# A change to a kernel

A Trainium2 kernel in raw Bass. Each change is traced through the code before it is run; then its result is given, and at the end why.

## The inputs

From the reference program:

~~~python
kernel_name = 'mk_flamingo_gated_d4_seqx_r4_c39a11'
~~~

The reference program's inputs, by name, type and shape:

~~~text
x: float32 [2, 1024, 256]
ctx_1024: float32 [2, 77, 256]
g_xattn: float32 [4]
g_ffn: float32 [4]
L0_ffn_w_gate: float32 [704, 256]
L0_ffn_w_up: float32 [704, 256]
L0_ffn_w_down: float32 [256, 704]
L1_xattn_Wq: float32 [256, 256]
L1_xattn_bq: float32 [256]
L1_xattn_Wk: float32 [256, 256]
L1_xattn_bk: float32 [256]
L1_xattn_Wv: float32 [256, 256]
L1_xattn_bv: float32 [256]
L1_xattn_We: float32 [256, 256]
L1_xattn_be: float32 [256]
L1_ffn_W1: float32 [256, 1024]
L1_ffn_b1: float32 [1024]
L1_ffn_W2: float32 [1024, 256]
L1_ffn_b2: float32 [256]
L2_xattn_ln_gamma: float32 [256]
L2_xattn_ln_beta: float32 [256]
L2_xattn_w_q: float32 [256, 1024]
L2_xattn_w_kv: float32 [256, 2048]
L2_xattn_w_out: float32 [1024, 256]
L2_xattn_b_out: float32 [256]
L2_xattn_gate: float32 [1]
L2_ffn_kernel: float32 [256, 256]
L2_ffn_bias: float32 [256]
L2_ffn_a: float32 [256, 16]
L2_ffn_b: float32 [16, 256]
L3_xattn_Wq: float32 [256, 256]
L3_xattn_bq: float32 [256]
L3_xattn_Wk: float32 [256, 256]
L3_xattn_bk: float32 [256]
L3_xattn_Wv: float32 [256, 256]
L3_xattn_bv: float32 [256]
L3_xattn_Wo: float32 [256, 256]
L3_xattn_bo: float32 [256]
L3_ffn_gate_w: float32 [16, 256]
L3_ffn_w_gate: float32 [16, 256, 128]
L3_ffn_w_up: float32 [16, 256, 128]
L3_ffn_w_down: float32 [16, 128, 256]
L3_ffn_sw_gate: float32 [256, 128]
L3_ffn_sw_up: float32 [256, 128]
L3_ffn_sw_down: float32 [128, 256]
~~~

## The kernel

This version passes the check below. Parts that the changes do not touch are left out, as marked.

~~~python
from contextlib import ExitStack
import concourse.bass as bass
from concourse import mybir
from concourse.alu_op_type import AluOpType as ALU
F32 = mybir.dt.float32
F32R = mybir.dt.float32r
BF16 = mybir.dt.bfloat16
I32 = mybir.dt.int32
ACT = mybir.ActivationFunctionType
AX_X = mybir.AxisListType.X
AX_XY = mybir.AxisListType.XY
RMAX = bass.bass_isa.ReduceOp.max
P = 128
D = 256
KD = D // P
B, S = 2, 1024
T = B * S // P
TB = T // B
SK = 77
H = 16
HK = H * SK
KT = -(-HK // P)
# ... lines 23 to 35 left out
SCORE_BANKS = [(0, 6), (6, 12), (12, 16)]
PT_CHUNKS = [(0, 4), (4, 8), (8, 10)]
# ... lines 38 to 59 left out
def has(t):
    return not isinstance(t, int) or 0 <= t < T
# ... lines 62 to 73 left out
def flamingo(nc, x_in, ctx_t, ctx_r, gates, tables, attn_in, bias_rows, fp4_in, ffn1_in, ffn2_in, moe_in,
             v_pairs, out):
    with ExitStack() as stack:
# ... lines 77 to 173 left out
        bank = [enter(nc.psum_tensor(f"bank{n}", [P, 512], F32)) for n in range(8)]
# ... lines 175 to 192 left out
        def link(dve, instruction):
            instruction.then_inc(chain, 1)
            dve.wait_ge(chain, chain_n.up())
# ... lines 196 to 199 left out
        FRONT = ("stat_ready", "rstd_ready", "xn_ready", "tr_filled", "tr_copied")
# ... lines 201 to 204 left out
        a_s = {l: stage_sems(f"att{l}", *FRONT, "s_ready", "s_read", "exp_done", "o_ready", "on_ready", "y_ready",
# ... lines 206 to 226 left out
        def ln_apply(dve, t, slot, s, dst):
            wait(dve, s["rstd_ready"], t + 1)
            return dve.tensor_scalar(dst, xt(t), mv[:, slot, 0:1], rstd[:, slot:slot + 1], ALU.subtract,
                                     ALU.mult)
        def transposes(pe, s, tr, blocks, banks):
            wait(pe, s["tr_copied"], tr.n - 1)
# ... lines 233 to 240 left out
        def take(act, s, tr, dst, rows, cols, banks, shape=None):
# ... lines 242 to 245 left out
            act.copy(dst, src).then_inc(s["tr_copied"], 1)
# ... lines 247 to 250 left out
        prob = [carve(work, at, (KT * P,)) for _ in range(2)]
# ... lines 252 to 290 left out
        OUT_BANKS = {1: [(0, 16)], 2: SCORE_BANKS, 3: [(0, 16)]}
# ... lines 292 to 328 left out
        before, total = {}, 0
        for part, l in (("kv", 3), ("bias", 3), ("kv", 2), ("bias", 2), ("kv", 1), ("bias", 1)):
# ... lines 331 to 398 left out
        def setup_vector(dve, part, l):
# ... lines 400 to 402 left out
            if part == "kv":
# ... lines 404 to 406 left out
                for t in range(nt):
# ... lines 408 to 416 left out
                    for bb in range(B):
                        kb = dve.tensor_tensor(
                            b["KB"][:, bb, t * hpt * SK:(t + 1) * hpt * SK].rearrange("p (h k) -> p h k", h=hpt),
                            b["kT"][:, t:t + 1, bb * SK:(bb + 1) * SK].to_broadcast([P, hpt, SK]),
                            hmask[e][:, :, None].to_broadcast([P, hpt, SK]), ALU.mult)
# ... lines 422 to 427 left out
                dve.tensor_copy(b["qbB"], b["qb"][:, :, None].to_broadcast([P, nt, 96])).then_inc(s["kb_ready"], 1)
# ... lines 429 to 439 left out
            if part == "bias":
                hi = hi_before[l]
                for t in range(nt):
                    for c0, c1 in head_chunks(hpt):
# ... lines 444 to 449 left out
                        dve.scalar_tensor_tensor(r, by_batch(bank[(nd - 1) % 4][0:64, 0:n * B * SK]),
                                                 float(e) ** -0.5, mid, ALU.mult,
                                                 ALU.subtract).then_inc(s["dve_read"], 1)
                        dve.wait_ge(s["dve_read"], nd)
                        link(dve, dve.tensor_copy(mid, r))
                        link(dve, dve.tensor_tensor(low, r[0:32], low, ALU.subtract))
        def crow_view(l, a, z, h0, n):
            return crow[l][a:z].rearrange("p (b x) -> p b x", b=B)[:, :, h0 * SK:(h0 + n) * SK]
# ... lines 458 to 488 left out
        def setup_pool(pool, l):
# ... lines 490 to 492 left out
            for bb in range(B):
                for j in range(3):
                    pool.tensor_tensor(vb[:, bb, :, j, 0:e], b["vp"][:, bb * KT:(bb + 1) * KT, :],
                                       pmask[:, :, j:j + 1].to_broadcast([P, KT, e]), ALU.mult)
# ... lines 497 to 522 left out
        def fp4_scale(dve, src, sc, inv, apply=True):
            link(dve, dve.tensor_reduce(sc, src.rearrange("p (a b) -> p a b", b=QB), AX_X, ALU.max,
                                        apply_absolute_value=True))
            link(dve, dve.tensor_scalar(sc, sc, 1.0 / 6.0, 1e-12, ALU.mult, ALU.max))
            link(dve, dve.reciprocal(inv, sc))
        def fp4_steps(dve, y, m, inv):
            link(dve, dve.scalar_tensor_tensor(
                y.rearrange("p (a b) -> p a b", b=QB), y.rearrange("p (a b) -> p a b", b=QB), NUDGE,
                inv[:, :, None].to_broadcast([y.shape[0], inv.shape[1], QB]), ALU.mult, ALU.mult))
# ... lines 532 to 554 left out
        def quantise_vector(dve, pieces):
            s = q_s
            for n in pieces:
# ... lines 558 to 569 left out
                sc, inv, m = wsc[n % 2][0:rows, 0:nb], winv[0:rows, 0:nb], wm[n % 2][0:rows, 0:cols]
                fp4_scale(dve, y, sc, inv)
# ... lines 572 to 575 left out
                else:
                    link(dve, ins)
                    link(dve, dve.tensor_tensor(y, y, m, ALU.add))
                    link(dve, dve.tensor_tensor(y, y, m, ALU.subtract))
                    y3 = y.rearrange("p (a b) -> p a b", b=QB)
                    dve.tensor_tensor(y3, y3, sc[:, :, None].to_broadcast([rows, nb, QB]),
                                      ALU.mult).then_inc(s["vector_ready"], 1)
                    dve.wait_ge(s["vector_ready"], n // 2 + 1)
        def misc_vector(dve):
# ... lines 585 to 589 left out
            link(dve, dve.tensor_reduce(small[0:NE, 8:9], wgs, AX_X, ALU.add))
            dve.tensor_scalar(small[0:NE, 9:10], small[0:NE, 8:9], 1e-24, None, ALU.max).then_inc(s["misc"], 1)
            dve.wait_ge(s["bias_hi"], 1)
            link(dve, dve.tensor_tensor(brest, braw[0:64], brow[0:64, :], ALU.subtract))
            link(dve, dve.tensor_copy(brow[0:64, :], brest))
            dve.tensor_tensor(brow[0:32, :], brest[0:32], brow[0:32, :], ALU.subtract)
# ... lines 596 to 601 left out
            link(dve, dve.tensor_scalar(w, w, MAGIC_INT, None, ALU.subtract))
# ... lines 603 to 610 left out
        def misc_pool(pool):
            s = q_s
            pc = 1
            for n in POOL_PIECES:
                y, rows, cols = fp4_piece(n)
                nb = cols // QB
                sc, m = wsc[n % 2][0:rows, 0:nb], wm[n % 2][0:rows, 0:cols]
                pool.wait_ge(s["m_ready"], n // 2 + 1)
                for op in (ALU.add, ALU.subtract):
# ... lines 620 to 623 left out
                pool.tensor_tensor(y3, y3, sc[:, :, None].to_broadcast([rows, nb, QB]),
# ... lines 625 to 631 left out
        def quantised_tensor(pe, part):
            s, na = q_s, before[part]
            def unit(blocks):
# ... lines 635 to 639 left out
            if part == "gate_up":
                for piece in range(4):
                    pe.wait_ge(s["pool_ready" if piece in POOL_PIECES else "vector_ready"], piece // 2 + 1)
                    y = fp4_piece(piece)[0]
                    for k in range(KD):
                        unit([(y[:, r * D + k * P:r * D + (k + 1) * P], r * FR) for r in range(4)])
                        na += 1
            if part == "down":
                pe.wait_ge(s["pool_ready"], 3)
                pe.wait_ge(s["vector_ready"], 3)
                for kt in range(0, FP // P, 2):
                    unit([(raw_d[:, rt, (kt + j) * P:(kt + j + 1) * P], j * D + rt * P)
                          for j in range(2) for rt in range(2)])
                    na += 1
            if part == "gate_w":
                pe.wait_ge(s["gw"], 1)
                unit([(wgs[:, k * P:(k + 1) * P], k * NE) for k in range(KD)])
# ... lines 657 to 664 left out
        def quantised_scalar(act, part):
            na = before[part]
            def unit(dst, cols, parts=None):
# ... lines 668 to 672 left out
            if part == "gate_up":
                for piece in range(4):
                    mat, half = piece // 2, piece % 2
                    for k in range(KD):
                        c = mat * FI + half * 4 * FR
                        unit(wguT[:, k, c:c + 4 * FR], 4 * FR)
                        na += 1
            if part == "down":
                for kt in range(0, FP // P, 2):
                    unit(wdT[:, kt:kt + 2, :], 2 * D, 2)
                    na += 1
            if part == "gate_w":
                unit(gwT[:], KD * NE, KD)
# ... lines 686 to 700 left out
        def split_pool(pool, l, n):
# ... lines 702 to 704 left out
            pool.tensor_tensor(lo, raw, hi.bitcast(F32), ALU.subtract).then_inc(w_lo_done, 1)
        TR34 = (3, 4)
        def att0_tensor(pe):
            s, tr = a_s[0], Count()
            def step(t, p):
                if has(t):
                    pe.wait_ge(s["tr_copied"], tr.n)
# ... lines 712 to 715 left out
                    last.then_inc(s["s_ready"], 1)
                if has(t - 1):
                    pe.wait_ge(s["exp_done"], t)
                    transposes(pe, s, tr, [(prob[1 - p][:, 0:SK], SK)], TR34)
# ... lines 720 to 723 left out
                if has(t - 1):
                    pe.wait_ge(s["tr_copied"], pt_unit)
# ... lines 726 to 731 left out
        def att0_scalar(act):
            s, tr = a_s[0], Count()
            def step(t, p):
# ... lines 735 to 738 left out
                if has(t):
                    act.wait_ge(s["s_read"], t + 1)
                    act.activation(prob[p][:, 0:SK], bank[p][:, 0:SK], ACT.Exp,
# ... lines 742 to 744 left out
        def att0_vector(dve):
            s = a_s[0]
            def step(t, p):
                if has(t):
                    dve.wait_ge(s["s_ready"], t + 1)
                    dve.tensor_reduce(small[:, p:p + 1], bank[p][:, 0:SK], AX_X, ALU.max,
                                      negate=True).then_inc(s["s_read"], 1)
# ... lines 752 to 771 left out
                first = 2
                for t in range(4):
                    ln_root(pool, t, t % 2, s)
                    if t:
                        split_pool(pool, "vw", t - 1)
                split_pool(pool, "vw", 3)
            with pool.Fori(first, T // 2) as i:
                for p in range(2):
                    ln_root(pool, 2 * i + p, p, s)
                if split:
                    for p in range(2):
                        split_pool(pool, l, 2 * i + p - 2)
            for n in range(T - 2, {1: T, 3: NE + 1}[l]) if split else ():
                split_pool(pool, l, n)
            end_stage(pool, "pool")
        def att_tensor(pe, l):
            s, tr = a_s[l], Count()
            e = WIDTH[l]
            nt = H * e // P
            ob = OUT_BANKS[l]
            no = len(ob)
            ot_units = max(1, nt // 4)
            v_cols = KT * 3 * (e + 1)
            row = {1: 0, 2: 2, 3: 4}[l]
            def step(t, p):
                if has(t):
                    pe.wait_ge(s["tr_copied"], tr.n)
                    for j, (h0, h1) in enumerate(SCORE_BANKS):
                        wait(pe, s["s_read"], 3 * t - 2 + j)
                        n, col = (h1 - h0) * SK, (t // TB) * HK + h0 * SK
                        dst = bank[j][:, 0:n]
                        for k in range(KD):
                            pe.matmul(dst, xnT[p][:, k, :], A[l][:, k, bass.ds(col, n)], start=k == 0, stop=False)
                        pe.matmul(dst, ones3[:], crow[l][:, bass.ds(col, n)], start=False,
                                  stop=True).then_inc(s["s_ready"], 1)
                if has(t - 2):
                    for u in range(ot_units):
                        n = min(4, nt)
                        pe.wait_ge(s["on_ready"], no * (t - 2) + (1 if no == 1 else 2 + u))
                        transposes(pe, s, tr, [(onorm[:, k * P:(k + 1) * P], P) for k in range(n * u, n * u + n)],
                                   TR34)
                    ot_unit = tr.n
                units = []
                if has(t - 1):
                    pe.wait_ge(s["exp_done"], t)
                    for c0, c1 in PT_CHUNKS:
                        transposes(pe, s, tr, [(prob[1 - p][:, k * P:(k + 1) * P], P) for k in range(c0, c1)], TR34)
                        units.append(tr.n)
                        if len(units) == 2:
                            if has(t - 2):
                                project(t, ot_unit)
                            values(t, 0, units, p)
                elif has(t - 2):
                    project(t, ot_unit)
                if has(t + 1):
                    pe.wait_ge(s["xn_ready"], t + 2)
                    transposes(pe, s, tr, [(xn[1 - p][:, k * P:(k + 1) * P], P) for k in range(KD)], TR34)
                if has(t - 1):
                    values(t, 1, units, p)
            def project(t, ot_unit):
                pe.wait_ge(s["tr_copied"], ot_unit)
                wait(pe, s["y_read"], t - 2)
                for k in range(nt):
                    pe.matmul(bank[7][:, 0:D], onormT[:, k, :], Wo[l][:, k, :], start=k == 0, stop=False)
                pe.matmul(bank[7][:, 0:D], ones3[:], brow[:, row * D:(row + 1) * D], start=False,
                          stop=True).then_inc(s["y_ready"], 1)
            def values(t, part, units, p):
                v0 = ((t - 1) // TB) * v_cols
                work_list = []
                for g, (h0, h1) in enumerate(ob):
                    for k in range(KT):
                        a, z = tile_heads(k)
                        a2, z2 = max(a, h0), min(z, h1 - 1)
                        if a2 <= z2:
                            work_list.append((g, k, a2, z2, a))
                first_half = [w for w in work_list if w[1] < 4 and (no == 1 or w[0] == 0)]
                items = first_half if part == 0 else [w for w in work_list if w not in first_half]
                for g, k, a, z, a0 in items:
                    mine = [w for w in work_list if w[0] == g]
                    h0 = ob[g][0]
# ... lines 852 to 858 stand in the diff
                                     Vb[l][:, bass.ds(v0 + (k * 3 + a - a0) * (e + 1), (z - a + 1) * (e + 1))],
                                     start=mine[0][1] == k, stop=mine[-1][1] == k, skip_group_check=True)
                    if mine[-1][1] == k:
                        last.then_inc(s["o_ready"], 1)
            pipeline(pe, -1, step, [(tr, 2 * (4 + ot_units))], T + 1)
            end_stage(pe, "pe")
        def att_scalar(act, l):
            s, tr = a_s[l], Count()
            nt = H * WIDTH[l] // P
            ot_units = max(1, nt // 4)
            def step(t, p):
                if has(t - 2):
                    for u in range(ot_units):
                        n = min(4, nt)
                        take(act, s, tr, onormT[:, n * u:n * u + n, :], P, n * P, TR34, n)
                if has(t - 1):
                    for c0, c1 in PT_CHUNKS:
                        take(act, s, tr, probT[:, c0:c1, :], P, (c1 - c0) * P, TR34, c1 - c0)
                if has(t + 1):
                    take(act, s, tr, xnT[1 - p], P, D, TR34, KD)
                if has(t):
                    act.wait_ge(s["s_read"], 3 * t + 3)
                    act.activation(prob[p][:, 0:HK], prob[p][:, 0:HK], ACT.Exp).then_inc(s["exp_done"], 1)
                    if l in w_hi_done:
                        split_scalar(act, l, t)
            if l in w_hi_done:
                act.wait_ge(*{1: (ld["w1"], 32), 3: (ld["moe"], 16)}[l])
            pipeline(act, -1, step, [(tr, 2 * (4 + ot_units))], T + 1)
            if l == 3:
                split_scalar(act, l, NE)
            end_stage(act, "act")
        def att_vector(dve, l):
            s = a_s[l]
            e = WIDTH[l]
            ob = OUT_BANKS[l]
            no = len(ob)
            gate = {1: tg[:, 1:2], 2: tg2[:], 3: tg[:, 3:4]}[l]
            mx = small[:, 32:48]
            rs = small[:, 48:64]
            def step(t, p):
                if has(t):
                    for j, (h0, h1) in enumerate(SCORE_BANKS):
                        n = h1 - h0
                        sc = bank[j][:, 0:n * SK].rearrange("p (h k) -> p h k", h=n)
                        dve.wait_ge(s["s_ready"], 3 * t + j + 1)
                        link(dve, dve.tensor_reduce(mx[:, h0:h1], sc, AX_X, ALU.max))
                        dve.tensor_tensor(prob[p][:, h0 * SK:h1 * SK].rearrange("p (h k) -> p h k", h=n), sc,
                                          mx[:, h0:h1, None].to_broadcast([P, n, SK]),
                                          ALU.subtract).then_inc(s["s_read"], 1)
                if has(t + 1):
                    ln_apply(dve, t + 1, 1 - p, s, xn[1 - p]).then_inc(s["xn_ready"], 1)
                if has(t + 2):
                    ln_stats(dve, t + 2, p, s, twice=l == 2)
                if has(t - 2):
                    dve.wait_ge(s["y_ready"], t - 1)
                    dve.scalar_tensor_tensor(xt(t - 2), bank[7][:, 0:D], gate, xt(t - 2), ALU.mult,
                                             ALU.add).then_inc(s["y_read"], 1)
                if has(t - 1):
                    for g, (h0, h1) in enumerate(ob):
                        n = h1 - h0
                        o = bank[5 + (g + 1 - p) % 2][:, 0:n * (e + 1)].rearrange("p (h e) -> p h e", h=n)
                        dve.wait_ge(s["o_ready"], no * (t - 1) + g + 1)
                        link(dve, dve.reciprocal(rs[:, h0:h1], o[:, :, e]))
                        dve.tensor_tensor(onorm[:, h0 * e:h1 * e].rearrange("p (h e) -> p h e", h=n), o[:, :, 0:e],
                                          rs[:, h0:h1, None].to_broadcast([P, n, e]),
                                          ALU.mult).then_inc(s["on_ready"], 1)
            pipeline(dve, -2, step, [(chain_n, 2 * (3 + 2 + no))], T + 1)
            end_stage(dve, "dve")
        def three(a, b):
            return (a[0], b[0]), (a[0], b[1]), (a[1], b[0])
        V_ITEMS = [(g, k, max(tile_heads(k)[0], h0), min(tile_heads(k)[1], h1 - 1))
                   for g, (h0, h1) in enumerate(SCORE_BANKS) for k in range(KT)
                   if max(tile_heads(k)[0], h0) <= min(tile_heads(k)[1], h1 - 1)]
        def att2_tensor(pe):
            s, tr = a_s[2], Count()
            no = len(SCORE_BANKS)
            def scores(t, p, j):
                h0, h1 = SCORE_BANKS[j]
                wait(pe, s["s_read"], 3 * t - 2 + j)
                n, col = (h1 - h0) * SK, (t // TB) * HK + h0 * SK
                dst = bank[j][:, 0:n]
                for i, (x_, a) in enumerate(three((xT_hi[p], xT_lo[p]), (a2_hi, a2_lo))):
                    for k in range(KD):
                        pe.matmul(dst, x_[:, k, :], a[:, bass.ds(col + k * B * HK, n)],
                                  start=i == 0 and k == 0, stop=False)
                pe.matmul(dst, ones3[:], crow[2][:, bass.ds(col, n)], start=False, stop=True).then_inc(s["s_ready"], 1)
            def project(t, unit):
                pe.wait_ge(s["tr_copied"], unit)
                wait(pe, s["y_read"], t - 2)
                for k in range(8):
                    for i, (o, w) in enumerate(three((onT_hi, onT_lo), (vw_hi, vw_lo))):
                        pe.matmul(bank[7][:, 0:D], o[:, k, :], w[:, VC + k * D:VC + (k + 1) * D],
                                  start=k == 0 and i == 0, stop=False)
                pe.matmul(bank[7][:, 0:D], ones3[:], brow[:, 2 * D:3 * D], start=False,
                          stop=True).then_inc(s["y_ready"], 1)
            def values(t, p, part, units):
                v0 = ((t - 1) // TB) * KT * 3 * VW[2]
                first = [w for w in V_ITEMS if w[0] == 0 and w[1] < 4]
                for g, k, a, z in first if part == 0 else [w for w in V_ITEMS if w not in first]:
                    mine = [w[1] for w in V_ITEMS if w[0] == g]
# ... lines 959 to 965 stand in the diff
                                         v[:, bass.ds(v0 + (k * 3 + a - a0) * VW[2], (z - a + 1) * VW[2])],
                                         start=k == mine[0] and i == 0, stop=k == mine[-1] and i == 2,
                                         skip_group_check=True)
# ... lines 969 to 975 stand in the diff
                        transposes(pe, s, tr, [(onorm[:, k * P:(k + 1) * P], P) for k in range(4 * u, 4 * u + 4)], TR34)
# ... lines 977 to 986 stand in the diff
                        transposes(pe, s, tr, [(prob[1 - p][:, k * P:(k + 1) * P], P) for k in range(*PT_CHUNKS[j])],
                                   TR34)
                        units.append(tr.n)
                if has(t - 1) and isinstance(t, int) and t == 1:
                    pe.wait_ge(w_lo_done, T + T + 4)
                if has(t - 2):
                    project(t, on_unit)
                if has(t - 1):
                    values(t, p, 0, units)
                if has(t + 1):
                    pe.wait_ge(s["xn_ready"], t + 2)
                    transposes(pe, s, tr, [(xn[1 - p][:, k * P:(k + 1) * P], P) for k in range(KD)], TR34)
                if has(t - 1):
                    values(t, p, 1, units)
            pipeline(pe, -1, step, [(tr, 2 * 6)], T + 1)
            end_stage(pe, "pe")
        def att2_scalar(act):
            s, tr = a_s[2], Count()
            def take_high(dst, n):
                src = bank[TR34[tr.odd]][:, 0:n * P].rearrange("p (a b) -> p a b", a=n)
                act.wait_ge(s["tr_filled"], tr.up())
                act.copy(dst, src).then_inc(s["hi_done"], 1)
            def step(t, p):
                if has(t - 2):
                    for u in range(2):
                        take_high(onT_hi[:, 4 * u:4 * u + 4, :], 4)
                if has(t - 1):
                    for c0, c1 in PT_CHUNKS:
                        take_high(probT_hi[:, c0:c1, :], c1 - c0)
                if has(t + 1):
                    take_high(xT_hi[1 - p][:], KD)
                if isinstance(t, int) and t == -1:
                    for n in range(4):
                        split_scalar(act, "vw", n)
                if has(t):
                    act.wait_ge(s["s_read"], 3 * t + 3)
                    act.activation(prob[p][:, 0:HK], prob[p][:, 0:HK], ACT.Exp).then_inc(s["exp_done"], 1)
            pipeline(act, -1, step, [(tr, 2 * 6)], T + 1)
            end_stage(act, "act")
        def att2_vector(dve):
            s, tr = a_s[2], Count()
            e, no = WIDTH[2], len(SCORE_BANKS)
            mx, rs = small[:, 32:48], small[:, 48:64]
            def take_low(dst, hi, n):
                src = bank[TR34[tr.odd]][:, 0:n * P].rearrange("p (a b) -> p a b", a=n)
# ... lines 1032 to 1049 stand in the diff
                if has(t + 1):
                    ln_apply(dve, t + 1, 1 - p, s, xn[1 - p]).then_inc(s["xn_ready"], 1)
                if has(t + 2):
                    ln_stats(dve, t + 2, p, s, twice=True)
                if has(t + 1):
                    take_low(xT_lo[1 - p][:], xT_hi[1 - p][:], KD)
                if has(t - 2):
                    dve.wait_ge(s["y_ready"], t - 1)
                    dve.scalar_tensor_tensor(xt(t - 2), bank[7][:, 0:D], tg2[:], xt(t - 2), ALU.mult,
                                             ALU.add).then_inc(s["y_read"], 1)
                if has(t - 1):
                    for g, (h0, h1) in enumerate(SCORE_BANKS):
                        n = h1 - h0
                        o = bank[5 + (g + 1 - p) % 2][:, 0:n * VW[2]].rearrange("p (h e) -> p h e", h=n)
                        dve.wait_ge(s["o_ready"], no * (t - 1) + g + 1)
                        link(dve, dve.reciprocal(rs[:, h0:h1], o[:, :, e]))
                        dve.tensor_tensor(onorm[:, h0 * e:h1 * e].rearrange("p (h e) -> p h e", h=n), o[:, :, 0:e],
                                          rs[:, h0:h1, None].to_broadcast([P, n, e]),
                                          ALU.mult).then_inc(s["on_ready"], 1)
            pipeline(dve, -2, step, [(tr, 2 * 6), (chain_n, 2 * (3 + 2 + no))], T + 1)
            end_stage(dve, "dve")
        HALF = FI // 2
        TR45 = (4, 5)
        def ffn0_tensor(pe):
            s, tr = f_s[0], Count()
            def step(t, p):
                units = []
                xq_unit = tr.n
                if has(t - 2):
                    pe.wait_ge(s["hq_ready"], t - 1)
                    for c0, c1 in ((0, 4), (4, 6)):
                        transposes(pe, s, tr, [(hq[p][:, k * P:(k + 1) * P], P) for k in range(c0, c1)], TR45)
                        units.append(tr.n)
                if has(t):
                    pe.wait_ge(s["tr_copied"], xq_unit)
                    for c in range(4):
                        if c == 0:
                            wait(pe, s["silu_done"], t)
                        if c == 2:
                            wait(pe, s["h_done"], t)
                        for k in range(KD):
                            last = pe.matmul(bank[c][:, 0:HALF], xnT[p][:, k, :],
                                             wguT[:, k, c * HALF:(c + 1) * HALF], start=k == 0, stop=k == 1)
                        if c % 2:
                            last.then_inc(s["gu_ready"], 1)
                if has(t - 2):
                    wait(pe, s["y_read"], t - 3)
                    for k in range(FP // P):
                        pe.wait_ge(s["tr_copied"], units[k // 4])
                        last = pe.matmul(bank[6 + p][:, 0:D], hqT[:, k, :], wdT[:, k, :], start=k == 0,
                                         stop=k == FP // P - 1)
                    last.then_inc(s["y_ready"], 1)
                if has(t + 1):
                    pe.wait_ge(s["xn_ready"], t + 2)
                    transposes(pe, s, tr, [(xq[1 - p][:, k * P:(k + 1) * P], P) for k in range(KD)], TR45)
            pipeline(pe, -1, step, [(tr, 6)], T + 1)
            end_stage(pe, "pe")
        def ffn0_scalar(act):
            s, tr = f_s[0], Count()
            def step(t, p):
                if has(t - 2):
                    for c0, c1 in ((0, 4), (4, 6)):
                        take(act, s, tr, hqT[:, c0:c1, :], P, (c1 - c0) * P, TR45, c1 - c0)
                if has(t):
                    wait(act, s["h_done"], t)
                    act.wait_ge(s["gu_ready"], 2 * t + 1)
                    for c in range(2):
                        last = act.activation(sg[:, c, :], bank[c][:, 0:HALF], ACT.Silu)
                    last.then_inc(s["silu_done"], 1)
                if has(t + 1):
                    take(act, s, tr, xnT[1 - p], P, D, TR45, KD)
            pipeline(act, -1, step, [(tr, 6)], T + 1)
            end_stage(act, "act")
        NH, NX = FI // QB, D // QB
        def ffn0_vector(dve):
            s = f_s[0]
            def step(t, p):
                q = 1 - p
                if has(t + 1):
                    link(dve, ln_apply(dve, t + 1, q, s, xn[q]))
                    sc, inv = qsc[q][:, 48:48 + NX], qinv[:, 48:48 + NX]
                    fp4_scale(dve, xn[q], sc, inv)
                    fp4_steps(dve, xn[q], xm[q], inv).then_inc(s["mx_ready"], 1)
                if has(t):
# ... lines 1134 to 1142 left out
                    sc, inv = qsc[p][:, 0:NH], qinv[:, 0:NH]
                    fp4_scale(dve, hy[p], sc, inv)
# ... lines 1145 to 1153 left out
        def ffn0_pool(pool):
# ... lines 1155 to 1160 left out
            def finish(y, m, dst, sc, n):
                plink(pool.tensor_tensor(y, y, m, ALU.add))
                plink(pool.tensor_tensor(y, y, m, ALU.subtract))
                return pool.tensor_tensor(dst.rearrange("p (a b) -> p a b", b=QB),
                                          y.rearrange("p (a b) -> p a b", b=QB),
                                          sc[:, :, None].to_broadcast([P, n, QB]), ALU.mult)
# ... lines 1167 to 1181 left out
        def group_transposes(pe, s, tr, t, j):
            pe.wait_ge(s["xn_ready"], t + 1)
            wait(pe, s["tr_copied"], tr.n)
# ... lines 1185 to 1203 left out
        def ffn1_tensor(pe):
# ... lines 1205 to 1207 left out
            def up(g, at, m):
# ... lines 1209 to 1211 left out
                for n, (w, a, k) in enumerate(passes):
# ... lines 1213 to 1215 left out
            def down(g, m):
# ... lines 1217 to 1220 left out
                for j in range(GT):
                    for n, (h, w) in enumerate(((r_hi, w12_hi), (r_hi, w12_lo), (r_lo, w12_hi))):
# ... lines 1223 to 1231 left out
            def group(g, at, front, first=False):
                pe.wait_ge(s["tr_copied"], tr.n)
# ... lines 1234 to 1247 left out
        def ffn1_scalar(act):
# ... lines 1249 to 1253 left out
            def unit(g, m):
# ... lines 1255 to 1261 left out
            def group(g, next_at, front, pieces=()):
                for m in range(NM1):
                    unit(g, m)
# ... lines 1265 to 1274 left out
        def ffn1_vector(dve):
            s = f_s[1]
            def side(g1, at, m):
                if m <= GT:
                    group_front_vector(dve, s, m, g1 * GT)
                if 2 <= m < GT + 2:
# ... lines 1281 to 1283 left out
                    dve.tensor_tensor(xg_lo[:, :, cols], bank[5][:, 0:D].rearrange("p (a b) -> p a b", a=KD),
                                      xg_hi[:, :, cols].bitcast(F32), ALU.subtract).then_inc(s["tr_copied"], 1)
# ... lines 1286 to 1291 left out
            def group(g, next_at, front, first=False):
                for m in range(NM1):
# ... lines 1294 to 1296 left out
                    dve.tensor_tensor(r_lo[m % 2][:], rf[m % 2], r_hi[m % 2][:].bitcast(F32),
                                      ALU.subtract).then_inc(s["lo_done"], 1)
# ... lines 1299 to 1307 left out
        def ffn2_tensor(pe):
            s, tr = f_s[2], Count()
            def step(t, p):
# ... lines 1311 to 1313 left out
                if has(t):
                    pe.wait_ge(s["tr_copied"], tr.n - 1 if has(t + 1) else tr.n)
# ... lines 1316 to 1350 left out
        def weights(part, e, which, k=0):
            at = e * EW + which * KD * EH
            return part[:, at:at + D] if which == 2 else part[:, at + k * EH:at + (k + 1) * EH]
        def moe_tensor(pe):
            s, tr = f_s[3], Count()
            def side(g1, e):
                if e in XT_AT:
                    group_transposes(pe, s, tr, g1 * GT + e - 2, e - 2)
                if e == LG_AT:
                    pe.wait_ge(s["tr_copied"], tr.n)
                    cols = bass.ds(g1 * 512, 512)
                    passes = [(w, a, k) for w, a in ((gw_hi, x_hi), (gw_hi, x_lo), (gw_lo, x_hi)) for k in range(KD)]
                    for n, (w, a, k) in enumerate(passes):
# ... lines 1364 to 1367 left out
                if e == BT_AT:
                    pe.wait_ge(s["tr_copied"], tr.n)
# ... lines 1370 to 1375 left out
                if e == CT_AT:
                    pe.wait_ge(s["comb_ready"], g1 + 1)
                    pe.wait_ge(s["tr_copied"], tr.n)
# ... lines 1379 to 1382 left out
            def gate_up(g, e):
                cols = bass.ds(g * 512, 512)
                for which, freed in ((0, "silu_done"), (1, "u_read")):
                    wait(pe, s[freed], prev_unit(g, e))
                    passes = [(w, a, k) for w, a in ((ew_hi, x_hi), (ew_hi, x_lo), (ew_lo, x_hi)) for k in range(KD)]
                    for n, (w, a, k) in enumerate(passes):
# ... lines 1389 to 1395 left out
            def down(g, e):
# ... lines 1397 to 1399 left out
                for j in range(GT):
                    for n, (h, w) in enumerate(((h_hi, ew_hi), (h_hi, ew_lo), (h_lo, ew_hi))):
# ... lines 1402 to 1432 left out
        def moe_scalar(act):
            s, tr = f_s[3], Count()
            def side(g1, e):
# ... lines 1436 to 1440 left out
                if e == LG_AT:
                    act.wait_ge(s["tr_filled"], tr.up())
                    act.copy(lgT, bank[5][0:NE, :]).then_inc(s["tr_copied"], 1)
                if e == BT_AT:
                    act.wait_ge(s["tr_filled"], tr.up())
                    act.copy(lg, bank[5][:, 0:GT * NE].rearrange("p (a b) -> p a b", a=GT)
                             ).then_inc(s["tr_copied"], 1)
# ... lines 1448 to 1450 left out
                if e == CT_AT:
                    act.wait_ge(s["tr_filled"], tr.up())
                    act.copy(combT, bank[5][0:96, :]).then_inc(s["tr_copied"], 1)
            def unit(g, e):
# ... lines 1455 to 1460 left out
            def group(g, front):
                for e in range(NU):
                    unit(g, e)
# ... lines 1464 to 1471 left out
        def moe_vector(dve):
# ... lines 1473 to 1475 left out
            dve.tensor_tensor(gw_lo[:], gwT[:], gw_hi[:].bitcast(F32), ALU.subtract).then_inc(s["gw_ready"], 1)
            def side(g1, e):
                if e - 1 in XT_AT:
# ... lines 1479 to 1481 left out
                    dve.tensor_tensor(x_lo[:, :, cols], bank[5][:, 0:D].rearrange("p (a b) -> p a b", a=KD),
                                      x_hi[:, :, cols].bitcast(F32), ALU.subtract).then_inc(s["tr_copied"], 1)
# ... lines 1484 to 1490 left out
                if e == Z_AT:
                    dve.wait_ge(s["rn_ready"], g1 + 1)
                    dve.wait_ge(s["tr_copied"], 7 * g1 + 6)
                    dve.tensor_tensor(lg, lg, small[:, 4:8, None].to_broadcast([P, GT, NE]),
                                      ALU.mult).then_inc(s["z_ready"], 1)
                if e == TOP_AT:
# ... lines 1497 to 1507 left out
                    link(dve, dve.tensor_reduce(small[:, 40:44], rep, AX_X, ALU.add))
                    link(dve, dve.reciprocal(small[:, 44:48], small[:, 40:44]))
                    for r in range(3):
                        last = dve.tensor_tensor(comb[:, :, 32 * r:32 * r + NE], rep,
                                                 small[:, 44:48, None].to_broadcast([P, GT, NE]), ALU.mult)
                    last.then_inc(s["comb_ready"], 1)
                if e == SPLIT_AT:
                    dve.wait_ge(s["tr_copied"], 7 * g1 + 7)
# ... lines 1516 to 1518 left out
                    link(dve, dve.tensor_tensor(combT[0:64], combT[0:64], two, ALU.subtract))
                    settle(dve)
                    link(dve, dve.tensor_copy(two, combT[0:64]))
                    dve.tensor_tensor(one, combT[0:32], one, ALU.subtract).then_inc(s["parts_ready"], 1)
            def unit(g, e, between):
# ... lines 1524 to 1535 left out
                dve.tensor_tensor(h_lo[slot(e)][:], hf[e % 2], h_hi[slot(e)][:].bitcast(F32),
                                  ALU.subtract).then_inc(s["h_ready"], 1)
# ... lines 1538 to 1543 left out
            def group(g, front, first=False):
                for e in range(NU):
                    unit(g, e, lambda: side(g + 1, e) if front else None)
# ... lines 1547 to 1666 left out
        def zero_pads(pool):
            for q in prob:
# ... lines 1669 to 1773 left out
~~~

## The check

Each version is built for the chip and then run in the instruction-level simulator with its race detector on. The run must end, and the outputs must be finite and agree with the reference within bounds. A version can fail by a data race, a semaphore race, a deadlock, NaN or inf, wrong values, a read of memory that it has not written, or a refusal by the build. The simulator fills memory that was never written with NaN and refuses most reads of bytes that still belong to an earlier tile. The race detector takes semaphore waits and drains, with what follows from them, as order. Queue order serves between TensorE's matmuls and transposes, except in the row-tile case below; on another engine it does not order a compute instruction's write after an earlier compute instruction's read, whatever the distance. It also counts as data races, when nothing orders them, two engines on one PSUM bank and 32-partition quadrant, reads included; two matmuls from different row tiles of one tiling mode into one bank and quadrant; and two Pool instructions in which different Q7 cores both read or both write the same 16 partitions, the cores being counted from each operand's start partition. A wait on an engine's compute instruction covers its earlier compute instructions. Most reads of SBUF or PSUM bytes last written under another tensor's name are refused, padding included.

## Change 1, to the kernel above

~~~diff
--- before.py
+++ after.py
@@ -852,7 +852,8 @@
                     if mine[0][1] == k:
                         wait(pe, s["on_ready"], no * (t - 1) + g - 1)
                     unit = [n for n, (c0, c1) in enumerate(PT_CHUNKS) if c0 <= k < c1][0]
-                    pe.wait_ge(s["tr_copied"], units[unit])
+                    if k == PT_CHUNKS[unit][0]:
+                        pe.wait_ge(s["tr_copied"], units[unit])
                     odd = (g + (1 - p)) % 2
                     dst = bank[5 + odd][:, (a - h0) * (e + 1):(z + 1 - h0) * (e + 1)]
                     last = pe.matmul(dst, probT[:, k, :],
@@ -959,7 +960,8 @@
                     h0, a0 = SCORE_BANKS[g][0], tile_heads(k)[0]
                     if k == mine[0]:
                         wait(pe, s["on_ready"], no * (t - 1) + g - 1)
-                    pe.wait_ge(s["tr_copied"], units[k // 4])
+                    if (g, k) in ((0, 0), (1, 4), (2, 8)):
+                        pe.wait_ge(s["tr_copied"], units[k // 4])
                     dst = bank[5 + (g + 1 - p) % 2][:, (a - h0) * VW[2]:(z + 1 - h0) * VW[2]]
                     for i, (q, v) in enumerate(three((probT_hi, probT_lo), (vw_hi, vw_lo))):
                         last = pe.matmul(dst, q[:, k, :],
@@ -969,7 +971,9 @@
                     if k == mine[-1]:
                         last.then_inc(s["o_ready"], 1)
             def step(t, p):
-                x_unit = tr.n
+                if has(t):
+                    pe.wait_ge(s["tr_copied"], tr.n)
+                    scores(t, p, 0)
                 if has(t - 2):
                     for u in range(2):
                         pe.wait_ge(s["on_ready"], no * (t - 2) + 2 + u)
@@ -977,10 +981,8 @@
                     on_unit = tr.n
                 units = []
                 for j in range(3):
-                    if has(t):
-                        if j == 0:
-                            pe.wait_ge(s["tr_copied"], x_unit)
-                        scores(t, p, j)
+                    if has(t) and j < 2:
+                        scores(t, p, j + 1)
                     if has(t - 1):
                         if j == 0:
                             pe.wait_ge(s["exp_done"], t)
@@ -1032,18 +1034,23 @@
                 dve.wait_ge(s["hi_done"], tr.up())
                 dve.tensor_tensor(dst, src, hi.bitcast(F32), ALU.subtract).then_inc(s["tr_copied"], 1)
             def step(t, p):
+                def shift(j):
+                    h0, h1 = SCORE_BANKS[j]
+                    n = h1 - h0
+                    sc = bank[j][:, 0:n * SK].rearrange("p (h k) -> p h k", h=n)
+                    dve.wait_ge(s["s_ready"], 3 * t + j + 1)
+                    link(dve, dve.tensor_reduce(mx[:, h0:h1], sc, AX_X, ALU.max))
+                    dve.tensor_tensor(prob[p][:, h0 * SK:h1 * SK].rearrange("p (h k) -> p h k", h=n), sc,
+                                      mx[:, h0:h1, None].to_broadcast([P, n, SK]),
+                                      ALU.subtract).then_inc(s["s_read"], 1)
+                if has(t):
+                    shift(0)
                 if has(t - 2):
                     for u in range(2):
                         take_low(onT_lo[:, 4 * u:4 * u + 4, :], onT_hi[:, 4 * u:4 * u + 4, :], 4)
-                for j, (h0, h1) in enumerate(SCORE_BANKS):
-                    if has(t):
-                        n = h1 - h0
-                        sc = bank[j][:, 0:n * SK].rearrange("p (h k) -> p h k", h=n)
-                        dve.wait_ge(s["s_ready"], 3 * t + j + 1)
-                        link(dve, dve.tensor_reduce(mx[:, h0:h1], sc, AX_X, ALU.max))
-                        dve.tensor_tensor(prob[p][:, h0 * SK:h1 * SK].rearrange("p (h k) -> p h k", h=n), sc,
-                                          mx[:, h0:h1, None].to_broadcast([P, n, SK]),
-                                          ALU.subtract).then_inc(s["s_read"], 1)
+                for j in range(3):
+                    if has(t) and j < 2:
+                        shift(j + 1)
                     if has(t - 1):
                         c0, c1 = PT_CHUNKS[j]
                         take_low(probT_lo[:, c0:c1, :], probT_hi[:, c0:c1, :], c1 - c0)
~~~

### Trace

1. The hunks, in order.
 - `att_tensor.values`: the `tr_copied` wait before each probT matmul becomes one wait at the first k of each PT chunk. It touches probT and banks 5 and 6.
 - `att2_tensor.values`: the same wait is kept only at (g,k) = (0,0), (1,4), (2,8). It touches probT_hi and probT_lo.
 - `att2_tensor.step`, first part: `x_unit` goes. `tr_copied >= tr.n` and `scores(t, p, 0)` move ahead of the onorm transposes (bank 0, `s_ready`).
 - `att2_tensor.step`, loop: `scores(t, p, j + 1)` runs for j = 0 and 1 before chunks 0 and 1 (banks 1 and 2).
 - `att2_vector.step`: a local `shift(j)` is defined. `shift(0)` runs before the onT `take_low` pair, then `shift(j + 1)` before chunks 0 and 1 (mx, prob[p], `s_read`, chain).

2. Hunk 1: does any matmul read a probT chunk whose copy was not awaited? The chunks are (0,4), (4,8), (8,10). For layers 1 and 3, `OUT_BANKS` is `[(0, 16)]`, so no = 1 and g = 0 only. KT is ceil(1232/128) = 10. Every tile k holds some head, so work_list is k = 0..9 in order. Part 0 takes k = 0..3 and waits `units[0]` at k = 0. Part 1 takes 4..9 and waits `units[1]` at 4 and `units[2]` at 8. The waits stand on the same queue ahead of k = 1..3, 5..7 and 9, and a count reached stays reached. Closed by `if k == PT_CHUNKS[unit][0]` together with the ascending k.

3. Hunk 2: V_ITEMS by hand, with 77 columns a head.
 - g = 0, heads 0..5, columns 0..461: k = 0..3.
 - g = 1, heads 6..11, columns 462..923: k = 3..7.
 - g = 2, heads 12..15, columns 924..1231: k = 7, 8, 9.
 - Part 0 is (0,0)..(0,3), with the wait for `units[0]` at (0,0).
 - Part 1 is (1,3), (1,4)..(1,7), (2,7), (2,8), (2,9).
 Item (1,3) needs chunk 0, awaited in part 0. Item (2,7) needs chunk 1, awaited at (1,4). Items (2,8) and (2,9) need chunk 2, awaited at (2,8). All three named pairs exist, so no wait is silently lost. `tr_copied` comes from `take_low`, which waited `hi_done`, so the high part is covered too.

4. Hunk 3: is x ready for the early scores? At t = -1 one unit (x for tile 0) is made, so at t = 0 tr.n = 1 and the wait asks for 1. The step t = 0 adds only x for tile 1, so t = 1 asks for 2. A step in the middle has six units: two onT, three prob, one x. The last unit of step t-1 is x of tile t. Its `take_low(xT_lo...)` comes in DVE's step t-1 before the y and o work, and its ACT copy comes before that step's Exp. Neither needs anything PE issues in step t, so the earlier wait cannot close a cycle. The value equals the old `x_unit`.

5. Score bank reuse: `scores(t,p,0)` waits `s_read >= 3t-2`. DVE's shift(0) of tile t-1 raises it to 3(t-1)+1 = 3t-2. For t = 5 that is 13, the first of 13, 14, 15. j = 1 and j = 2 ask for 3t-1 and 3t, all from the previous DVE step. Banks 0..2 are apart from 3 and 4 (transposes), 5 and 6 (o) and 7 (y). No bank is shared by unordered engines here.

6. Could the new interleaving deadlock? With base = tr.n at the start of step t, the queues run as follows.
 - PE: scores 0, onT unit 1, onT unit 2, scores 1, chunk 0, scores 2, chunk 1, chunk 2, project, values 0, x, values 1.
 - DVE: shift 0, take onT twice, shift 1, take chunk 0, shift 2, take chunks 1 and 2, then ln, x, y, o.
 - ACT: onT twice, three chunks, x, Exp.
 `transposes` waits one unit back. onT unit 2 asks for base, chunk 0 asks for base+1 and chunk 1 for base+2. DVE supplies base+1 and base+2 after shift 0, whose scores PE issued first. Shift 1 needs scores 1, and PE reaches those after onT unit 2, which needs only base and `on_ready` from DVE's step t-1 (3(t-2)+3 at most). Shift 2 needs scores 2, issued right after chunk 0. Chunk 0 needs `exp_done >= t`, given by ACT's previous step. Chunk 2 needs base+4, the take of chunk 0... corrected by count: chunk 0 completes base+3 and chunk 2 asks for base+3. DVE gives it before shift 2, whose scores are already issued. No cycle appears.

7. The tail of the step: x transposes need `xn_ready` t+2, which DVE gives after the take of chunk 2. In part 1, group 2 asks for `on_ready` 3(t-1)+1, from DVE's group 0, whose inputs are part 0's matmuls, x and y, all earlier on PE. This closes as well.

8. Is prob[p] overwritten too early by shift(0)? Tile t-2 in prob[p] was transposed by PE in step t-1. In that step DVE waited `hi_done` for all three chunks, and ACT had waited `tr_filled` for them. So DVE's new first write in step t is ordered after those reads, and after the Exp that PE awaited by `exp_done`. At t = 0 and 1 no such reader exists within this stage. Moving shift(0) ahead of the onT takes drops nothing it relied on.

9. mx write after read on DVE: queue order does not serve. shift(0) of t writes mx[0:6], last read by shift(0) of t-1. The link in shift(1) of t-1 is a wait on a later DVE instruction and covers it. mx[12:16] is read last in shift(2) of t-1. The link in shift(0) of t covers it before shift(2) of t. Each reduce is also linked before the subtract reads it, which meets the Trainium skill's VectorE warning that DRAIN does not make a same-engine read-after-write safe.

10. onT and x parts: ACT overwrites onT_hi after `tr_filled` of this step's onorm transposes, which lie behind project(t-1) on PE. The Trainium skill's TensorE page has matmuls completing in program order. onT_lo follows through `hi_done`. xT_hi[1-p] is overwritten after the x transposes, behind all scores of t-1. Scores(t,p,0) reads slot p and is not touched.

11. Counts and bounds: PE, ACT and DVE still count units in the order 2, 3, 1, and the totals 2*6 hold. DVE still makes three links in the shifts, so `chain_n` is unchanged. At t = T and T+1 `has(t)` is false, so scores and shifts drop out on both sides together, while chunks run for t = T. The closure takes t and p of its own step and is called inside it. `s_ready` increments in order j = 0, 1, 2, matching `3 * t + j + 1`. No operand changes shape or memory.

12. Weighing: no fault is found. The riskiest new access is shift(0)'s early write of prob[p], closed by the previous step's three `dve.wait_ge(s["hi_done"], tr.up())`. The next is the thinned wait at (2,7), closed by the wait kept at (1,4). The stage's first waits and the body of `pipeline` are left out, but the changed code asks nothing new of them. The forecast is a pass.

Verdict before the run: it passes the check (chance of passing: 95 in 100).

### Result

The version passed the check.

## Why change 1 passed

A near version failed with a data race:

~~~text
RaceCondition: Single-core race (core 0)
READ(probT_hi_63) without proper synchronization with prior op WRITE(probT_hi_63) which is Activation instruction #517, but this READ is only synchronized with Activation instructions through #516.
Prior Instruction I-7097 : ACT TensorCopy wait:S[att2_tr_filled]>=88 out=[dt.float32r@probT_hi_63_set+512:[[1280, 128], [1, 512]]] in=[dt.float32@bank4_set:[[512, 128], [1, 512]]]  update:S[att2_hi_done]++1
[cut]
~~~

From that version to this one:

~~~diff
--- before.py
+++ after.py
@@ -961,5 +961,5 @@
                     if k == mine[0]:
                         wait(pe, s["on_ready"], no * (t - 1) + g - 1)
-                    if (g, k) == (0, 0) or (part == 1 and (g, k) in ((0, 4), (1, 8))):
+                    if (g, k) in ((0, 0), (1, 4), (2, 8)):
                         pe.wait_ge(s["tr_copied"], units[k // 4])
                     dst = bank[5 + (g + 1 - p) % 2][:, (a - h0) * VW[2]:(z + 1 - h0) * VW[2]]
~~~

The likeliest break was a wait dropped from `values` in `att2_tensor` while its chunk of `probT_hi` was still being copied. The near version kept waits only at (0,0), (0,4) and (1,8). Group 0 ends at k = 3 and group 1 runs k = 3..7, so the last two pairs never occur.

The message's write starts at offset 512 and covers 512 elements, which is k = 4..7, chunk 1. Its `>=88` dates it. Steps -1 and 0 make one unit each, step 1 four, steps 2 to 14 six each, giving 84. In step 15, units 85 and 86 are onT, 87 is chunk 0 and 88 is chunk 1.

In the near version, steps 1 to 14 are covered by the x transposes: their `wait(pe, s["tr_copied"], tr.n - 1)` reaches chunk 1. At t = 15 `has(t + 1)` is false. The reader is likely the matmul of (1,4). Group 2's `on_ready` wait comes later on the queue and covers chunk 2.

The passing version has (1,4) in the condition, so `units[1]` is awaited before k = 4..7. That count follows `hi_done`, hence the copy. The rule, from the check and the message, is that a read on another engine needs a wait reaching the write.

The trace in hindsight. The forecast was right. Step 3 decided it: it lists the items by group, finds that (0,0), (1,4) and (2,8) all exist, and puts each wait ahead of its chunk's first read. Step 6 corrects its own "Chunk 2 needs base+4" to base+3, which recounts correctly. Step 3 rests on `tile_heads`, whose body is left out, though 77 columns a head gives the same lists. Steps 6 and 12 rest on the partly printed `transposes` and the unprinted `pipeline`. The pass settles, for the simulator, the doubts about a deadlock, the early write of `prob[p]` and the reuse of `mx`; the chip was not run.

To carry over. When per-matmul waits are thinned to named (group, tile) pairs, list the work items and confirm that each pair exists and precedes its chunk's first read. Repeat this for the last trips, where another block's wait may drop out.
